# A change to a kernel

A Trainium2 kernel in raw Bass for eight cores. Each change is traced through the code before it is run; then its result is given, and at the end why.

## The inputs

The reference program's inputs, by name, type and shape, before any split over the cores:

~~~text
L0_attn_x: float32 [4, 1024, 128]
L0_attn_Wq: float32 [128, 128]
L0_attn_Wk: float32 [128, 128]
L0_attn_Wv: float32 [128, 128]
L0_attn_Wo: float32 [128, 128]
L0_attn_bo: float32 [128]
L0_attn_rel_emb: float32 [17]
L0_ffn_W_in: float32 [128, 128]
L0_ffn_b_in: float32 [128]
L0_ffn_W_gate: float32 [128, 8]
L0_ffn_b_gate: float32 [8]
L0_ffn_W1: float32 [8, 128, 512]
L0_ffn_b1: float32 [8, 512]
L0_ffn_W2: float32 [8, 512, 128]
L0_ffn_b2: float32 [8, 128]
L0_ffn_W_out: float32 [128, 128]
L0_ffn_b_out: float32 [128]
~~~

## The kernel

This version passes the check below. Parts that the changes do not touch are left out, as marked.

~~~python
from contextlib import ExitStack
from itertools import islice
import concourse.bass as bass
from concourse import mybir
F32 = mybir.dt.float32
BF16 = mybir.dt.bfloat16
I32 = mybir.dt.int32
ALU = mybir.AluOpType
ACT = mybir.ActivationFunctionType
AXX = mybir.AxisListType.X
P = 128
CORES = 8
BATCH = 4
SEQ = 1024
TILES = SEQ // P
QS = TILES // 2
CHUNK = 512
TPC = CHUNK // P
EXPERTS = 8
HID = 512
HT = HID // P
# ... lines 22 to 33 left out
NEWTON_STEPS = 3
MASKED = -1e30
LOWEST = -3e38
# ... lines 37 to 43 left out
K1, K1_ALL = columns(("ident", P), ("qlo", 1), ("klo", 1), ("klo0", 1), ("qbias", 1),
# ... lines 45 to 47 left out
K1_FIRST, P1_FIRST = K1["shift"].start, P1["w_out"].start
P2, P2_ALL = columns(("bo", P), ("rel", CLIP + 1), ("wv", P),
                     ("wq", GROUPS * P), ("wk", GROUPS * P), ("wo", GROUPS * P))
def consts(padded):
# ... lines 52 to 55 left out
    c[:, K1["ident"]] = np.eye(P)
    c[p, K1["shift"].start + 160 + p] = 1.0
    c[:, K1["neg"]] = np.where(p[None, :] > p[:, None], MASKED, 0.0)
    c[:, K1["qlo"]] = (1.0 * (r == 26) - ((r >= HD) & (r < 2 * HD)))[:, None]
    c[:, K1["qbias"]] = 1.0 * (r == 26)[:, None]
    klo = 1.0 * ((r == 24) | (r == 25)) - ((r >= 2 * HD) & (r < 3 * HD))
    c[:, K1["klo"]] = klo[:, None]
    c[:, K1["klo0"]] = (klo + (MASKED if padded else 0.0) * (r == 26))[:, None]
    c[:, K1["kbias"]] = 1.0 * ((r >= 24) & (r <= 26))[:, None]
    c[:, K1["pad"]] = 1.0 if padded else 0.0
    c[:, K1["order"]] = EXPERTS - np.arange(EXPERTS)
    c[p, K1["head"].start + p // 32] = 1.0
    return c
def build(nc, x, k1, p1, p2, w1, w2, out):
    ctx = ExitStack()
    with ctx:
        def sb(name, shape, dt=F32):
            return ctx.enter_context(nc.sbuf_tensor(name, shape, dt))
        def sem(name):
            return ctx.enter_context(nc.semaphore(name))
        PS = ctx.enter_context(nc.psum_tensor("PS", [P, 8, CHUNK], F32))
        bank = [PS[:, i, :] for i in range(8)]
        X = sb("X", [P, TILES, P])
        c1, par1, par2 = sb("c1", [P, K1_ALL]), sb("par1", [P, P1_ALL]), sb("par2", [P, P2_ALL])
        ident, shift, neg, order = (c1[:, K1[n]] for n in ("ident", "shift", "neg", "order"))
# ... lines 81 to 86 left out
        weights = sb("weights", [P, 4, W_PART], BF16)
        w1_hi, w1_lo = (weights[:, k, :].rearrange("p (e h) -> p e h", e=EXPERTS) for k in (0, 1))
        w2_hi, w2_lo = (weights[:, k, :].rearrange("p (e t d) -> p e t d", e=EXPERTS, t=HT) for k in (2, 3))
        stage_km = sb("stage_km", [P, 2 * W_PART])
# ... lines 91 to 93 left out
        ident_bf, neg_bf = sb("ident_bf", [P, P], BF16), sb("neg_bf", [P, P], BF16)
        b2o, b2_hi, b2_lo = sb("b2o", [PAIR, P]), sb("b2_hi", [PAIR, P], BF16), sb("b2_lo", [PAIR, P], BF16)
        bn, mv = sb("bn", [P, TILES, 6]), sb("mv", [P, TILES, 2])
        rstd, var_eps, newton = sb("rstd", [P, TILES]), sb("var_eps", [P, TILES]), sb("newton", [P, TILES])
        xn = sb("xn", [P, TILES, P])
        t_hi, t_lo = sb("t_hi", [P, SEQ], BF16), sb("t_lo", [P, SEQ], BF16)
        xnT, h32 = sb("xnT", [P, 2, CHUNK]), sb("h32", [P, 2, CHUNK])
        shared = sb("shared", [P, (EXPERTS + HT) * CHUNK])
# ... lines 102 to 110 left out
        mid32 = part_of_shared(2, HT, CHUNK)
        mid_hi, mid_lo = sb("mid_hi", [P, 2, HT, CHUNK], BF16), sb("mid_lo", [P, 2, HT, CHUNK], BF16)
        routeT = sb("routeT", [PAIR, CHUNK], BF16)
        route_pair = sb("route_pair", [P, TILES, PAIR], BF16)
        logits, oh1, oh2, rtmp, route = (sb(n, [P, TILES, EXPERTS]) for n in ("logits", "oh1", "oh2", "rtmp", "route"))
        top1, top2, rt1, rt2 = (sb(n, [P, TILES]) for n in ("top1", "top2", "rt1", "rt2"))
        wq_sc = sb("wq_sc", [P, 2, GROUPS * P])
        wa_hi, wa_lo = sb("wa_hi", [P, 3, GROUPS, P], BF16), sb("wa_lo", [P, 3, GROUPS, P], BF16)
        wv_hi, wv_lo = sb("wv_hi", [P, P], BF16), sb("wv_lo", [P, P], BF16)
        A, A0 = sb("A", [P, BAND]), sb("A0", [P, BAND])
        sq_far, rel_diff, keep = sb("sq_far", [P, 1]), sb("rel_diff", [P, CLIP]), sb("keep", [P, 1])
        msk, m2 = sb("msk", [P, P]), sb("m2", [P, P])
# ... lines 123 to 129 stand in the diff
        RING = 4
        shared_at[0] = 0
        T = part_of_shared(RING, 4, BAND)
        cs, turned = part_of_shared(2, CHUNK), part_of_shared(CHUNK)
        mxp = sb("mxp", [P, RING, 4, 3])
        M4 = sb("M4", [P, RING, P], BF16)
        nmax, nmr = sb("nmax", [P, RING, 4]), sb("nmr", [P, RING, 4])
        PT = sb("PT", [P, RING, 4, P])
        rec = sb("rec", [P, 4 * QS])
# ... lines 139 to 152 left out
        s_scale, s_scaled, s_ahi, s_aw = (sem("attention_" + n) for n in ("scale", "scaled", "hi", "weights_ready"))
        s_out = sem("stored")
        s_last_tile = [sem(f"last_tile{t}_full") for t in range(2)]
        s_last_added = [sem(f"last_tile{t}_added") for t in range(2)]
        s_guess, s_root = sem("root_guessed"), sem("root_ready")
        s_root_chain, s_root_step = sem("root_chain"), sem("root_step")
        def ffn_semaphores(n):
            return {s: sem(f"ffn{n}_{s}") for s in (
                "xn_ready", "tr_full", "xnT_ready", "h_full", "hi_ready", "h32_ready", "lo_ready", "lg_full",
                "lg_ready", "rt_d", "rt_e", "route_ready", "rT_full", "rT_ready", "b2_full", "b2_added",
                "up_full", "mid32_ready", "hi_act", "hi_dve", "lo_dve", "lo_pool", "dn_full", "added")}
# ... lines 164 to 170 stand in the diff
        b_free = [sem(f"attn_b_free{u}") for u in range(2)]
        block = ctx.enter_context(nc.Block())
        chain = [0]
        def gap(dve, ins):
            chain[0] += 1
            count = chain[0]
            ins.then_inc(s_vc, 1)
            yield
            dve.wait_ge(s_vc, count)
        def advance(steps, n):
            for _ in range(n):
                next(steps, None)
        def finish(steps):
            for _ in steps:
                pass
        reader = {3: None, 4: None, 5: None, 6: None, 7: None}
        def wait_bank(pe, b):
            if reader[b] is not None:
                pe.wait_ge(*reader[b])
        BLANKS = (26, 4, 2)
        BLANKS_BEHIND = {1: 5, 2: 4, 3: 4}
        def pe_blank(pe, times):
            blank = route_pair[:].rearrange("p t e -> p (t e)")
            for _ in range(times):
                pe.matmul(bank[3][:, 0:TILES * PAIR], blank[:, 0:P], blank, start=True, stop=True)
        def dve_layer_norm(dve, t0, tiles, xn_ready, root_by_pool=False, step=1):
            ts = slice(t0, t0 + step * (tiles - 1) + 1, step)
            for t in range(t0, t0 + step * tiles, step):
                ins = dve.bn_stats(bn[:, t, :], X[:, t, :])
            yield from gap(dve, ins)
            for t in range(t0, t0 + step * tiles, step):
                ins = dve.bn_aggr(mv[:, t, :], bn[:, t, :])
            yield from gap(dve, ins)
            yield from gap(dve, dve.tensor_scalar(var_eps[:, ts], mv[:, ts, 1], LN_EPS, None, ALU.add))
            guess = dve.tensor_scalar(rstd[:].bitcast(I32)[:, ts], var_eps[:].bitcast(I32)[:, ts], -0.5, ROOT_GUESS,
                                      ALU.mult, ALU.add)
            if root_by_pool:
                guess.then_inc(s_guess, 1)
                yield
# ... lines 210 to 221 stand in the diff
                yield
        def pool_root(pool, n, c):
            ts = tiles_of(n, c)
            pool.wait_ge(s_guess, 1)
            for step in range(NEWTON_STEPS):
                pool.tensor_tensor(newton[:, ts], rstd[:, ts], rstd[:, ts], ALU.mult).then_inc(s_root_chain, 1)
                pool.wait_ge(s_root_chain, 3 * step + 1)
                pool.tensor_tensor(newton[:, ts], newton[:, ts], var_eps[:, ts], ALU.mult).then_inc(s_root_chain, 1)
                pool.wait_ge(s_root_chain, 3 * step + 2)
                pool.tensor_scalar(newton[:, ts], newton[:, ts], -0.5, 1.5, ALU.mult, ALU.add).then_inc(s_root_chain, 1)
                pool.wait_ge(s_root_chain, 3 * step + 3)
                ins = pool.tensor_tensor(rstd[:, ts], rstd[:, ts], newton[:, ts], ALU.mult)
                ins.then_inc(s_root if step == NEWTON_STEPS - 1 else s_root_step, 1)
                if step < NEWTON_STEPS - 1:
                    pool.wait_ge(s_root_step, step + 1)
        def pe_transpose_tiles(pe, b, t0, tiles, xn_ready, seen, tr_full, step=1):
            wait_bank(pe, b)
            for k in range(tiles):
                pe.wait_ge(xn_ready, seen + k + 1)
                ins = pe.matmul(bank[b][:, P * k:P * (k + 1)], xn[:, t0 + step * k, :], ident, start=(k == 0), stop=True,
                                is_transpose=True, skip_group_check=True)
# ... lines 243 to 249 left out
        def act_w1_hi_of(act, e):
            act.wait_ge(s_st1_first if e == 0 else s_st1[0], 16)
            act.activation(weights[:, 0, expert(e)], stage[:, 0, expert(e)], ACT.Identity).then_inc(s_hi, 1)
        def act_w1_hi(act, k):
            act.wait_ge(s_st1[k], 16)
            act.activation(weights[:, 0, piece(k)], stage[:, 0, piece(k)], ACT.Identity).then_inc(s_hi, EPP)
# ... lines 256 to 265 left out
        def pe_fold(pe, e):
# ... lines 267 to 272 left out
            for ht in range(HT):
                ins = pe.matmul(bank[b][:, P * ht:P * (ht + 1)], w2_turned[:, e, ht, :], w_out, start=(ht == 0),
                                stop=True, skip_group_check=True)
            ins.then_inc(s_fold, 1)
            reader[b] = (s_lo2, e + 1)
        def act_fold(act, e):
            act.wait_ge(s_fold, e + 1)
            act.activation(w2_hi[:, e, :, :].rearrange("p t d -> p (t d)"), bank[fold_bank(e)], ACT.Identity,
                           scale=0.5).then_inc(s_hi2, 1)
        def dve_fold(dve, e):
            dve.wait_ge(s_hi2, e + 1)
            dve.scalar_tensor_tensor(out=w2_lo[:, e, :, :].rearrange("p t d -> p (t d)"), in0=bank[fold_bank(e)],
                                     scalar=0.5, in1=w2_hi[:, e, :, :].rearrange("p t d -> p (t d)"),
                                     op0=ALU.mult, op1=ALU.subtract).then_inc(s_lo2, 1)
        B2_BANK = 5
        def pe_fold_bias(pe):
# ... lines 289 to 291 left out
            reader[B2_BANK] = (s_b2sum, 1)
        def act_fold_bias(act):
            act.wait_ge(s_b2sum, 1)
            act.activation(b2_hi[:], b2o[:], ACT.Identity, scale=0.5).then_inc(s_b2hi, 1)
        def dve_fold_bias(dve):
            dve.wait_ge(s_b2full, 1)
            dve.tensor_tensor(b2o[:], bank[B2_BANK][0:PAIR, 0:P], b_out[0:PAIR, :], ALU.add).then_inc(s_b2sum, 1)
        def dve_fold_bias_lo(dve):
            dve.wait_ge(s_b2hi, 1)
            dve.scalar_tensor_tensor(out=b2_lo[:], in0=b2o[:], scalar=0.5, in1=b2_hi[:],
                                     op0=ALU.mult, op1=ALU.subtract).then_inc(s_b2, 1)
# ... lines 303 to 314 left out
        def normed(n, c):
            return sum(tiles for _, tiles in CHUNKS[n][:c + 1])
# ... lines 317 to 325 left out
        def buffer_columns(n, q):
            width = CHUNK // (MID_BUFFERS[n] // 2)
# ... lines 328 to 334 left out
        def wait_part(engine, n, kind, q, k):
            column = {"hi": 2, "lo": 3}[kind]
            who = PARTS[n][k][column]
            mine = [i for i, part in enumerate(PARTS[n]) if part[column] == who]
            engine.wait_ge(F[n][f"{kind}_{who}"], q * len(mine) + mine.index(k) + 1)
        def pe_ffn_transposes(pe, n, c):
# ... lines 341 to 343 left out
            reader[b] = (F[n]["xnT_ready"], c + 1)
        def pe_ffn_hidden(pe, n, c):
# ... lines 346 to 350 left out
            reader[b] = (F[n]["h32_ready"], c + 1)
        def pe_ffn_gate(pe, n, c):
# ... lines 353 to 355 left out
            for k in range(CHUNKS[n][c][1]):
                ins = pe.matmul(bank[b][:, EXPERTS * k:EXPERTS * (k + 1)], h32[:, c, P * k:P * (k + 1)],
                                w_gate, start=(k == 0), stop=True, skip_group_check=True)
            ins.then_inc(F[n]["lg_full"], 1)
            reader[b] = (F[n]["lg_ready"], c + 1)
        def ffn_pe(pe, n):
            f, CH = F[n], len(CHUNKS[n])
            def route_rows(c):
# ... lines 364 to 368 left out
                for k in range(tiles):
                    ins = pe.matmul(bank[7][0:PAIR, P * k:P * (k + 1)], route_pair[:, t0 + step_of(n, c) * k, :], ident_bf[:],
                                    start=(k == 0), stop=True, skip_group_check=True)
                ins.then_inc(f["rT_full"], 1)
                reader[7] = (f["rT_ready"], c + 1)
# ... lines 374 to 414 left out
            def last_down(c, e):
                q = c * EXPERTS + e
                hi, lo = mid_of(mid_hi, n, q, 0, HT), mid_of(mid_lo, n, q, 0, HT)
                for k in range(len(PARTS[n])):
                    wait_part(pe, n, "hi", q, k)
                    wait_part(pe, n, "lo", q, k)
                for t in range(CHUNKS[n][c][1]):
                    wait_bank(pe, 6 + t)
                    o, cols = bank[6 + t][:, P * t:P * (t + 1)], slice(P * t, P * (t + 1))
                    for ht in range(HT):
# ... lines 425 to 427 left out
                        ins = pe.matmul(o, m_l, w2_hi[:, e, ht, :], start=False, stop=(ht == HT - 1),
                                        skip_group_check=True)
                    ins.then_inc(s_last_tile[t], 1)
            def down(c, e):
# ... lines 432 to 435 left out
                hi, lo = mid_of(mid_hi, n, q, 0, HT), mid_of(mid_lo, n, q, 0, HT)
# ... lines 437 to 439 left out
                for k, (first, last, _, _) in enumerate(PARTS[n]):
                    wait_part(pe, n, "hi", q, k)
                    wait_part(pe, n, "lo", q, k)
                    for ht in range(first, last):
                        for t in range(CHUNKS[n][c][1]):
                            o, cols = bank[4 + s][:, P * t:P * (t + 1)], slice(P * t, P * (t + 1))
                            m_h, m_l = hi[:, ht, cols], lo[:, ht, cols]
                            pe.matmul(o, m_h, w2_hi[:, e, ht, :], start=(ht == 0 and t == 0), stop=False,
                                      skip_group_check=True)
                            pe.matmul(o, m_h, w2_lo[:, e, ht, :], start=False, stop=False, skip_group_check=True)
                            ins = pe.matmul(o, m_l, w2_hi[:, e, ht, :], start=False, stop=(ht == HT - 1),
                                            skip_group_check=True)
# ... lines 452 to 498 left out
        def act_ffn_transposed(act, n, c):
            act.wait_ge(F[n]["tr_full"], c + 1)
            act.activation(xnT[:, c, 0:width_of(n, c)], bank[INPUT_BANKS[n, c][0]][:, 0:width_of(n, c)],
                           ACT.Identity).then_inc(F[n]["xnT_ready"], 1)
        def act_ffn_hidden_hi(act, n, c):
            act.wait_ge(F[n]["h32_ready"], c + 1)
            act.activation(t_hi[:, tokens_of(n, c)], h32[:, c, 0:width_of(n, c)],
                           ACT.Identity).then_inc(F[n]["hi_ready"], 1)
# ... lines 507 to 510 left out
        def act_route_exp(act, n, c):
            ts = tiles_of(n, c)
            act.wait_ge(F[n]["rt_d"], c + 1)
            act.activation(rt2[:, ts], rt1[:, ts], ACT.Exp).then_inc(F[n]["rt_e"], 1)
        def ffn_act(act, n):
            f, CH = F[n], len(CHUNKS[n])
            def route_copy(c):
                act.wait_ge(f["rT_full"], c + 1)
                act.activation(routeT[:, 0:width_of(n, c)], bank[7][0:PAIR, 0:width_of(n, c)],
                               ACT.Identity).then_inc(f["rT_ready"], 1)
# ... lines 521 to 529 left out
            for c in range(CH):
                for e in range(EXPERTS):
# ... lines 532 to 536 left out
                    if (n, c, e) == (1, 0, 3):
                        act.wait_ge(s_k2, 16)
                        act.activation(neg_bf[:], neg, ACT.Identity).then_inc(s_bf, 1)
# ... lines 540 to 551 left out
                    for k, (first, last, hi_by, _) in enumerate(PARTS[n]):
# ... lines 553 to 561 left out
                        if n == 2 and hi_by == "act":
                            act.wait_ge(f["mid32_ready"], q * HT + last)
                            act.activation(mid_of(mid_hi, n, q, first, last), units_of(n, c, q, first, last),
                                           ACT.Identity).then_inc(f["hi_act"], 1)
# ... lines 566 to 587 left out
        def dve_ffn_hidden(dve, n, c):
            dve.wait_ge(F[n]["h_full"], c + 1)
            dve.tensor_scalar(h32[:, c, 0:width_of(n, c)], bank[INPUT_BANKS[n, c][1]][:, 0:width_of(n, c)], b_in, None,
                              ALU.add).then_inc(F[n]["h32_ready"], 1)
# ... lines 592 to 601 left out
        def dve_ffn_gate(dve, n, c):
            tiles = CHUNKS[n][c][1]
            dve.wait_ge(F[n]["lg_full"], c + 1)
            dve.tensor_tensor(logits[:, tiles_of(n, c), :],
                              bank[INPUT_BANKS[n, c][2]][:, 0:tiles * EXPERTS].rearrange("p (t e) -> p t e", t=tiles),
                              b_gate.unsqueeze(1).to_broadcast([P, tiles, EXPERTS]),
                              ALU.add).then_inc(F[n]["lg_ready"], 1)
# ... lines 609 to 616 left out
        def route_weights(dve, n, c):
            ts = tiles_of(n, c)
# ... lines 619 to 640 left out
        def ffn_dve(dve, n):
            f, CH = F[n], len(CHUNKS[n])
            def parts(c, e, between, n_between):
# ... lines 644 to 646 left out
                for k, (first, last, hi_by, lo_by) in enumerate(PARTS[n]):
                    hi, lo = mid_of(mid_hi, n, q, first, last), mid_of(mid_lo, n, q, first, last)
                    units = units_of(n, c, q, first, last)
                    if hi_by == "dve":
                        dve.wait_ge(f["mid32_ready"], q * HT + last)
                        dve.tensor_copy(hi, units).then_inc(f["hi_dve"], 1)
                        advance(between, n_between)
                    if lo_by == "dve":
                        wait_part(dve, n, "hi", q, k)
                        dve.tensor_tensor(lo, units, hi, ALU.subtract).then_inc(f["lo_dve"], 1)
                        advance(between, n_between)
            def add(c, e):
                q, (t0, tiles) = c * EXPERTS + e, CHUNKS[n][c]
                if (n, c, e) == (2, 1, EXPERTS - 1):
                    dve.wait_ge(f["added"], q)
                    for k in range(tiles):
                        t = t0 + step_of(n, c) * k
                        dve.wait_ge(s_last_tile[k], 1)
                        dve.scalar_tensor_tensor(out=X[:, t, :], in0=bank[6 + k][:, P * k:P * (k + 1)],
                                                 scalar=route[:, t, e:e + 1], in1=X[:, t, :],
                                                 op0=ALU.mult, op1=ALU.add).then_inc(s_last_added[k], 1)
# ... lines 668 to 671 left out
                for k in range(tiles):
                    t = t0 + step_of(n, c) * k
                    ins = dve.scalar_tensor_tensor(out=X[:, t, :], in0=bank[4 + e % 2][:, P * k:P * (k + 1)],
                                                   scalar=route[:, t, e:e + 1], in1=X[:, t, :],
                                                   op0=ALU.mult, op1=ALU.add)
                ins.then_inc(f["added"], 1)
            def add_bias(c, e):
# ... lines 679 to 682 left out
                dve.tensor_tensor(Xc, bank[6][:, 0:P * tiles].rearrange("p (t d) -> p t d", t=tiles), Xc,
                                  ALU.add).then_inc(f["b2_added"], 1)
# ... lines 685 to 697 left out
            for c in range(CH):
                for e in range(EXPERTS):
# ... lines 700 to 724 left out
                    else:
                        if (c, e) == (0, 2):
                            dve.wait_ge(a["x_added"], LAST_BLOCK + 1)
                            norm = dve_layer_norm(dve, *CHUNKS[2][1], F[2]["xn_ready"], root_by_pool=True, step=step_of(2, 1))
# ... lines 729 to 752 left out
                    if (n, c) == (1, 1):
                        if e == 4:
                            attn_dve_input(dve, 0)
                        if e >= 5:
                            attn_dve_project(dve, 2 * (e - 5))
                    behind = c * EXPERTS + e - DOWN_LAG[n]
                    if behind >= 0:
                        add(*divmod(behind, EXPERTS))
                    if e == ROUTE_AT[n, c] + 1:
                        add_bias(c, e)
                    if (n, c) == (1, 1) and e >= 5:
                        attn_dve_project(dve, 2 * (e - 5) + 1)
            for behind in range(CH * EXPERTS - DOWN_LAG[n], CH * EXPERTS):
                add(*divmod(behind, EXPERTS))
# ... lines 767 to 775 left out
        def dve_band(dve):
            dve.wait_ge(s_p2, 16)
            dve.wait_ge(s_k2, 16)
            yield from gap(dve, dve.tensor_scalar(rel_diff[:], rel[:, 0:CLIP], rel[:, CLIP:CLIP + 1], None,
                                                  ALU.subtract))
            yield from gap(dve, dve.memset(A[:], 0.0))
            for dist in range(CLIP):
                yield from gap(dve, dve.scalar_tensor_tensor(out=A[:, EDGE:], in0=shift[:, 144 + dist:144 + dist + P + CLIP],
                                                             scalar=rel_diff[:, dist:dist + 1], in1=A[:, EDGE:],
                                                             op0=ALU.mult, op1=ALU.add))
            yield from gap(dve, dve.tensor_scalar(A[:], A[:], rel[:, CLIP:CLIP + 1], None, ALU.add))
            dve.tensor_scalar(msk[:], neg, 0.0, None, ALU.is_lt)
            yield from gap(dve, dve.tensor_scalar(m2[:], A[:, P:], -1.0, 1.0, ALU.mult, ALU.add))
            yield from gap(dve, dve.tensor_tensor(m2[:], m2[:], msk[:], ALU.mult))
            yield from gap(dve, dve.tensor_tensor(A[:, P:], A[:, P:], m2[:], ALU.add))
            dve.tensor_copy(A0[:, P:], A[:, P:])
            yield from gap(dve, dve.tensor_scalar(keep[:], c1[:, K1["pad"]], -1.0, 1.0, ALU.mult, ALU.add))
            yield from gap(dve, dve.tensor_scalar(A0[:, 0:P], A[:, 0:P], keep[:], c1[:, K1["pad"]],
                                                  ALU.mult, ALU.add))
        def attention_weight(i):
            return (wq_sc[:, 0, :], wq_sc[:, 1, :], wk)[i]
        def wa_flat(w, i):
            return w[:, i, :, :].rearrange("p g c -> p (g c)")
        def act_attention_weights(act, step):
            if step == 0:
# ... lines 801 to 806 stand in the diff
                act.activation(wq_sc[:, 0, :], wq, ACT.Identity, scale=sq_far[:]).then_inc(s_scaled, 1)
            elif step == 1:
                act.wait_ge(s_scaled, 1)
                act.activation(wa_flat(wa_hi, 0), attention_weight(0), ACT.Identity)
                act.activation(wa_flat(wa_hi, 1), attention_weight(1), ACT.Identity)
            else:
                act.activation(wa_flat(wa_hi, 2), attention_weight(2), ACT.Identity)
                act.activation(wv_hi[:], wv, ACT.Identity).then_inc(s_ahi, 1)
# ... lines 815 to 822 left out
        PROJ = []
        LOWERED = GROUPS - 1
        for g in range(LOWERED):
            PROJ += [(KEY_ODD, g), (FAR, g), (NEAR, g)]
        EVEN = len(PROJ)
        PROJ += [(KEY_EVEN, g) for g in range(GROUPS)]
        LATE = EVEN + 2
        BEHIND = range(6, EVEN)
        KEYS = [i for i, (what, _) in enumerate(PROJ) if what in (KEY_EVEN, KEY_ODD)]
        PROJ_BANKS = (7, 6, 7, 6, 7, 6, 7, 4, 5, 7, 4, 6, 5)
        def proj_bank(i):
            return PROJ_BANKS[i]
        ATTN_INPUT_BANK = (7, 6)
        def attn_pe_input(pe, chunk):
            b = ATTN_INPUT_BANK[chunk]
            pe_transpose_tiles(pe, b, TPC * chunk, TPC, a["xn_ready"], TPC * chunk, a["tr_full"])
            reader[b] = (a["lo_ready"], chunk + 1)
        def attn_act_input(act, chunk):
            act.wait_ge(a["tr_full"], chunk + 1)
            act.activation(t_hi[:, CHUNK * chunk:CHUNK * (chunk + 1)], bank[ATTN_INPUT_BANK[chunk]],
                           ACT.Identity).then_inc(a["hi_ready"], 1)
        def attn_dve_input(dve, chunk):
            cols = slice(CHUNK * chunk, CHUNK * (chunk + 1))
# ... lines 846 to 848 left out
        def attn_pe_project(pe, i):
            what, g = PROJ[i]
            chunk = 1 if what == KEY_EVEN else 0
            cols = slice(CHUNK * chunk, CHUNK * (chunk + 1))
            w = {FAR: 0, NEAR: 1}.get(what, 2)
            b = proj_bank(i)
            if i in (0, EVEN):
                pe.wait_ge(a["hi_ready"], chunk + 1)
                pe.wait_ge(s_aw, 1)
            wait_bank(pe, b)
            pe.matmul(bank[b], wa_hi[:, w, g, :], t_hi[:, cols], start=True, stop=False)
            pe.matmul(bank[b], wa_lo[:, w, g, :], t_hi[:, cols], start=False, stop=False)
# ... lines 861 to 867 stand in the diff
            pe.matmul(bank[k], wa_hi[:, w, LOWERED, :], t_hi[:, 0:CHUNK], start=True, stop=False)
            pe.matmul(bank[k], wa_lo[:, w, LOWERED, :], t_hi[:, 0:CHUNK], start=False, stop=False)
            pe.matmul(bank[k], wa_hi[:, w, LOWERED, :], t_lo[:, 0:CHUNK], start=False,
                      stop=True).then_inc(a["ip_full"], 1)
        def attn_act_hi_in_place(act, k):
            act.wait_ge(a["ip_full"], k + 1)
            bias = c1[:, K1["kbias" if IN_PLACE[k][0] == KEY_ODD else "qbias"]]
            act.activation(ip_hi[:, k, :], bank[k], ACT.Identity, bias=bias).then_inc(a["ip_hi"], 1)
        def attn_pe_lower_in_place(pe, k):
            pe.wait_ge(a["ip_hi"], k + 1)
# ... lines 878 to 883 stand in the diff
            act.activation(dst, bank[k], ACT.Identity).then_inc(a["ip_done"], 1)
        def attn_act_project(act, i):
            act.wait_ge(a["pr_full"], i + 1)
            if i >= PBUF:
                act.wait_ge(a["pr_done"], i + 1 - PBUF)
            bias = c1[:, K1["qbias" if PROJ[i][0] in (FAR, NEAR) else "kbias"]]
            act.activation(pr_hi[:, i % PBUF, :], bank[proj_bank(i)], ACT.Identity, bias=bias).then_inc(a["pr_hi"], 1)
        def keys_full(i):
            what, g = PROJ[i]
            return Kfull[int(what == KEY_EVEN)][:, g, :]
        def attn_dve_project(dve, i):
            what, g = PROJ[i]
            dve.wait_ge(a["pr_hi"], i + 1)
            src, hi = bank[proj_bank(i)], pr_hi[:, i % PBUF, :]
            if what in (FAR, NEAR):
                dst = QF[:, g, :] if what == FAR else QB[:, g, :]
                dve.scalar_tensor_tensor(out=dst, in0=hi, scalar=c1[:, K1["qlo"]], in1=src,
                                         op0=ALU.mult, op1=ALU.add).then_inc(a["pr_done"], 1)
                return
            lo = 0
            if what == KEY_EVEN:
                lo = P
                dve.scalar_tensor_tensor(out=keys_full(i)[:, 0:P], in0=hi[:, 0:P], scalar=c1[:, K1["klo0"]],
                                         in1=src[:, 0:P], op0=ALU.mult, op1=ALU.add)
            dve.scalar_tensor_tensor(out=keys_full(i)[:, lo:], in0=hi[:, lo:], scalar=c1[:, K1["klo"]],
                                     in1=src[:, lo:], op0=ALU.mult, op1=ALU.add).then_inc(a["pr_done"], 1)
        def key_place(what, g, j):
            return KM[:, g, j, :].rearrange("p (s two k) -> p s two k", two=2, k=P)[:, :, int(what == KEY_ODD), :]
        def attn_pool_keys(pool, i, first=0, last=4):
# ... lines 913 to 919 stand in the diff
                                         head.unsqueeze(2).to_broadcast([P, QS, P]), ALU.mult)
            if last == 4:
                ins.then_inc(a["k_ready"], 1)
        def attn_pool_keys_in_place(pool):
            pool.wait_ge(a["ip_done"], 1)
            pool.wait_ge(a["k_first"], 1)
            for j in range(4):
                head = c1[:, K1["head"].start + j:K1["head"].start + j + 1]
                ins = pool.tensor_tensor(key_place(KEY_ODD, LOWERED, j),
                                         Kfull[0][:, LOWERED, :].rearrange("p (s k) -> p s k", k=P),
# ... lines 930 to 936 stand in the diff
                                     scale=head)
            if last == 4:
                ins.then_inc(ready, 1)
        def attn_dve_keys(dve, i):
            dve.wait_ge(s_lo, EXPERTS - 1)
            dve.wait_ge(s_lo2, EXPERTS)
            dve.wait_ge(a["pr_done"], i + 1)
            for j in range(4):
                head = c1[:, K1["head"].start + j:K1["head"].start + j + 1]
                ins = dve.tensor_scalar(key_place(*PROJ[i], j), keys_full(i).rearrange("p (s k) -> p s k", k=P),
                                        head, None, ALU.mult)
            ins.then_inc(a["k_first"], 1)
        def value_bank(r):
            return (3, 7)[r]
        def attn_pe_values(pe, r):
            wait_bank(pe, value_bank(r))
            for k in range(TPC):
                tok = slice(P * (TPC * r + k), P * (TPC * r + k + 1))
                o = bank[value_bank(r)][:, P * k:P * (k + 1)]
                pe.matmul(o, t_hi[:, tok], wv_hi[:], start=(k == 0), stop=False, skip_group_check=True)
                pe.matmul(o, t_hi[:, tok], wv_lo[:], start=False, stop=False, skip_group_check=True)
                ins = pe.matmul(o, t_lo[:, tok], wv_hi[:], start=False, stop=True, skip_group_check=True)
            ins.then_inc(a["v_full"], 1)
            reader[value_bank(r)] = (a["v_ready"], r + 1)
        def attn_act_values(act, r):
            act.wait_ge(a["v_full"], r + 1)
            if r == 0:
                act.wait_ge(s_one, 1)
            act.activation(vaug[:, TPC * r:TPC * (r + 1), :, 0:HD].rearrange("p t h d -> p (t h) d"),
                           bank[value_bank(r)].rearrange("p (th d) -> p th d", d=HD), ACT.Identity).then_inc(a["v_ready"], 1)
# ... lines 967 to 971 left out
        def far_steps(s):
            far = 2 * P * s
            if far + BAND <= CHUNK:
                return [(0, far, True)]
            return [(0, CHUNK, False), (CHUNK, far, True)]
        def far_pieces(s):
            return sum(k1_ > k0 for k0, k1_, _ in far_steps(s))
        HALVES = [(t, n, u) for t, (g, s) in enumerate(STAGES) for n in range(len(far_steps(s))) for u in range(2)]
        UNITS = [(t, kt) for t, (g, s) in enumerate(STAGES) for kt in range(2 * s + 2)]
        def lowered_by(t):
            return sum(s > 0 for _, s in STAGES[:t + 1])
        last_unit = [max(i for i, (t, _) in enumerate(UNITS) if t == st) for st in range(len(STAGES))]
# ... lines 984 to 988 left out
        def attention_events():
# ... lines 990 to 1017 left out
            late = None
# ... lines 1019 to 1021 left out
            while k <= len(HALVES) or ready or lowered is not None or lower is not None or small or late or norm or route:
# ... lines 1023 to 1027 left out
                if lowered is not None:
                    ready.extend(i for i, (st, _) in enumerate(UNITS) if st == lowered)
                    lowered = None
                began, read, reads_late = units_done, None, None
                if late is None and lower is None and small and (small[0][0] <= k or k > len(HALVES)):
                    _, step, g = small.pop(0)
                    reads_late = (step, g)
                while credit >= 1 and ready:
                    unit()
                    credit -= 1
                    if lower is not None and late is None:
                        read, lowered, lower = ("MA", lower), lower, None
                        ev.append(("MP", lowered))
                if lower is not None and late is None:
# ... lines 1042 to 1049 left out
                if late or read:
                    ev.append(late or read)
# ... lines 1052 to 1054 left out
                if late == ("FGD", 0):
# ... lines 1056 to 1061 left out
                if late == ("OD", LAST_BLOCK // 2):
                    norm = NORM_ROUNDS
                late = (reads[reads_late[0]], reads_late[1]) if reads_late else None
# ... lines 1065 to 1070 left out
        def block_bank(w):
            return 6 if w == LAST_BLOCK else 7
        def pe_event(pe, kind, i):
            if kind == "B":
                t, n, u = HALVES[i]
                g, s = STAGES[t]
                if i == 0:
                    pe.wait_ge(a["ip_done"], len(IN_PLACE))
                if i == 1:
                    wait_bank(pe, value_bank(0))
                if t % 2 == 0 and 2 * t < len(STAGES) and n == 0 and u == 0:
                    pe.wait_ge(a["pr_done"], EVEN + g + 1)
                    pe.wait_ge(a["k_ready"], g + 1 if g < LOWERED else GROUPS + 1)
                    if g < LOWERED:
                        pe.wait_ge(a[("k_first", "k_second", "k_third")[g]], 1)
                if i >= 2:
                    pe.wait_ge(b_free[u], i // 2)
                k0, k1_, band = far_steps(s)[n]
                far = k1_ - k0
                qs = slice(P * s, P * (s + 1))
                for j in (2 * u, 2 * u + 1):
                    if band:
                        pe.matmul(bank[j][:, far + P:far + BAND], ident_bf[:], neg_bf[:],
                                  start=True, stop=False, skip_group_check=True)
                    if far:
                        ins = pe.matmul(bank[j][:, 0:far], QF[:, g, qs], KM[:, g, j, k0:k1_],
                                        start=not band, stop=True, skip_group_check=True)
                    if band:
                        ins = pe.matmul(bank[j][:, far:far + BAND], QB[:, g, qs], KM[:, g, j, k1_:k1_ + BAND],
                                        start=False, stop=True, skip_group_check=True)
                ins.then_inc(b_full[u], 1)
                for k in range(BLANKS_BEHIND.get(i, 0)):
                    if k == 0:
                        wait_bank(pe, 7)
                    pe.matmul(bank[7], ident_bf[:], t_hi[:, 0:CHUNK], start=True, stop=True)
            elif kind == "MP":
# ... lines 1107 to 1110 left out
                pe.wait_ge(a["m4_ready"], n)
                wait_bank(pe, 7)
                pe.matmul(bank[7][:, 0:P], ident_bf[:], QF[:, g, P * s:P * (s + 1)], start=True, stop=False,
                          skip_group_check=True)
                pe.matmul(bank[7][:, 0:P], M4[:, i % RING, :], ident_bf[:], start=False, stop=True,
                          skip_group_check=True).then_inc(a["mt_full"], 1)
                reader[7] = (a["mt_done"], n)
            elif kind == "S":
# ... lines 1119 to 1121 left out
                if kt == 0 and s:
                    pe.wait_ge(a["mt_done"], lowered_by(t))
                wait_bank(pe, 4 + i % 2)
                if kt == 2 * s:
                    pe.wait_ge(a["td_ready"], t + 1)
                for j in range(4):
                    o = slice(P * j, P * (j + 1))
                    if kt >= 2 * s:
                        ins = pe.matmul(bk[:, o], T[:, t % RING, j, P * (kt - 2 * s):P * (kt - 2 * s + 1)], ident,
                                        start=(j == 0), stop=True, is_transpose=True, skip_group_check=True)
                    else:
                        ins = pe.matmul(bk[:, o], KM[:, g, j, P * kt:P * (kt + 1)], QF[:, g, P * s:P * (s + 1)],
                                        start=(j == 0), stop=True, skip_group_check=True)
                ins.then_inc(a["s_full"], 1)
                reader[4 + i % 2] = (a["exp_done"], i + 1)
            elif kind == "PV":
# ... lines 1138 to 1140 left out
                if i == 0:
                    pe.wait_ge(a["v_ready"], 2)
# ... lines 1143 to 1146 left out
                for j in range(4):
                    ins = pe.matmul(bank[6][32 * j:32 * (j + 1), o], vaug[:, (1 - kt % 2) * QS + kt // 2, 4 * g + j, :],
                                    PT[:, i % RING, j, :], start=(kt == 0), stop=(kt == 2 * s + 1),
                                    skip_group_check=True)
                ins.then_inc(a["pv_done"], 1)
                reader[6] = (a["cs_ready"], t // QS + 1)
            elif kind == "O":
# ... lines 1154 to 1156 left out
                slots = sorted({s for _, _, s in block_steps(i)})
                for k, g, s in block_steps(i):
                    o = slice(P * slots.index(s), P * (slots.index(s) + 1))
                    ins = pe.matmul(bank[b][:, o], ctxn[:, P * k:P * (k + 1)], wo[:, g, :], start=(k == 0),
                                    stop=(k >= QS // 2), skip_group_check=True)
                ins.then_inc(a["o_full"], 1)
                reader[b] = (a["x_added"], i + 1)
# ... lines 1164 to 1169 left out
        def act_event(act, kind, i):
            if kind == "S":
                if i >= RING:
                    act.wait_ge(a["pv_done"], i + 1 - RING)
                act.wait_ge(a["s_full"], i + 1)
                act.activation(PT[:, i % RING, :, :], bank[4 + i % 2].rearrange("p (j q) -> p j q", j=4),
                               ACT.Exp).then_inc(a["exp_done"], 1)
            elif kind == "MA":
# ... lines 1178 to 1180 left out
                act.wait_ge(a["mt_full"], lowered_by(i))
                act.activation(QF[:, g, P * s:P * (s + 1)], bank[7][:, 0:P], ACT.Identity).then_inc(a["mt_done"], 1)
            elif kind == "CS":
# ... lines 1184 to 1186 left out
                act.activation(cs[:, i % 2, :], bank[6], ACT.Identity).then_inc(a["cs_ready"], 1)
# ... lines 1188 to 1193 left out
            elif kind == "M" and i in (1, 2):
                attn_act_keys(act, EVEN + 2, a["k_third"], 2 * i - 2, 2 * i)
        def pool_event(pool, kind, i):
            if kind == "M":
                r = i % RING
                m4v = M4[:, r, :].rearrange("p (j r) -> p j r", r=32)
                pool.wait_ge(a["nmax_ready"], i + 1)
                if i >= RING:
                    pool.wait_ge(a["s_full"], last_unit[i - RING] + 1)
                lowest = nmax
                if STAGES[i][1]:
                    n, lowest = lowered_by(i), nmr
                    pool.tensor_copy(m4v[:, :, 24], nmax[:, r, :]).then_inc(a["m_chain"], 1)
                    pool.wait_ge(a["m_chain"], n)
                    pool.tensor_tensor(m4v[:, :, 25], nmax[:, r, :], m4v[:, :, 24], ALU.subtract).then_inc(a["m4_ready"], 1)
                    pool.wait_ge(a["m4_ready"], n)
                    pool.tensor_tensor(nmr[:, r, :], m4v[:, :, 24], m4v[:, :, 25], ALU.add).then_inc(a["nm_ready"], 1)
                    pool.wait_ge(a["nm_ready"], n)
                pool.tensor_tensor(T[:, r, :, :], T[:, r, :, :],
                                   lowest[:, r, :].unsqueeze(2).to_broadcast([P, 4, BAND]),
                                   ALU.add).then_inc(a["td_ready"], 1)
                if i < 4:
                    attn_pool_keys(pool, KEYS[-1], i, i + 1)
                if i == 4:
                    pool.wait_ge(a["xn_ready"], TPC)
                    pool.tensor_tensor(X[:, 0:QS, :], X[:, 0:QS, :], bo.unsqueeze(1).to_broadcast([P, QS, P]),
                                       ALU.add).then_inc(a["x_biased"], 1)
        first_route = route_weights(nc.vector, 2, 0)
        first_norm = dve_layer_norm(nc.vector, *CHUNKS[2][0], F[2]["xn_ready"], step=step_of(2, 0))
        def normalise(dve, i):
            blocks = turned.rearrange("p (c r) -> p c r", r=32)
            dve.wait_ge(a["cs_ready"], i + 1)
            yield from gap(dve, dve.transpose(turned, cs[:, i % 2, :]))
            yield from gap(dve, dve.reciprocal(rec[:], blocks[:, :, HD]))
            yield from gap(dve, dve.tensor_tensor(blocks[:, :, 0:HD], blocks[:, :, 0:HD],
                                                  rec[:].unsqueeze(2).to_broadcast([P, 4 * QS, HD]), ALU.mult))
# ... lines 1230 to 1232 left out
        def dve_event(dve, kind, i):
            if kind == "R":
# ... lines 1235 to 1246 left out
                if t >= RING:
                    dve.wait_ge(a["s_full"], last_unit[t - RING] + 1)
# ... lines 1249 to 1251 left out
                for j in (2 * u, 2 * u + 1):
                    ins = dve.tensor_tensor_reduce(out=T[:, r, j, :], in0=bank[j][:, far:far + BAND], in1=a_[:],
                                                   scale=1.0, scalar=LOWEST, op0=ALU.mult, op1=ALU.max,
                                                   accum_out=mxp[:, r, j, 2:3])
                ins.then_inc(b_free[u], 1)
            elif kind == "M":
                g, s = STAGES[i]
                r = i % RING
                steps = sum(len(far_steps(STAGES[t][1])) for t in range(i + 1))
                for u in range(2):
# ... lines 1262 to 1270 stand in the diff
                dve.wait_ge(a["o_full"], i + 1)
                if i:
                    dve.wait_ge(a["x_added"], i)
                else:
                    dve.wait_ge(a["x_biased"], 1)
                slots = sorted({s for _, _, s in block_steps(i)})
                Xq = X[:, slots[0]:slots[-1] + 1:slots[-1] - slots[0], :]
                dve.tensor_tensor(Xq, bank[block_bank(i)][:, 0:P * len(slots)].rearrange("p (t d) -> p t d", d=P), Xq,
                                  ALU.add).then_inc(a["x_added"], 1)
# ... lines 1280 to 1293 left out
            elif kind == "FGD":
                dve_ffn_hidden_lo(dve, 2, 0)
                dve_ffn_gate(dve, 2, 0)
        def attention_pe(pe):
            attn_pe_values(pe, 0)
            for k in range(len(IN_PLACE)):
                attn_pe_lower_in_place(pe, k)
            attn_pe_input(pe, 1)
# ... lines 1302 to 1307 stand in the diff
            attn_act_in_place(act, 0)
            attn_act_in_place(act, 1)
            attn_act_input(act, 1)
            attn_act_in_place(act, 2)
            attn_act_project(act, EVEN)
            attn_act_project(act, EVEN + 1)
            attn_act_values(act, 0)
# ... lines 1315 to 1320 stand in the diff
        def attention_dve(dve):
            dve.wait_ge(F[1]["added"], 2 * EXPERTS)
            finish(dve_layer_norm(dve, TPC, TPC, a["xn_ready"]))
            for i in BEHIND:
                if i == BEHIND[-1]:
                    attn_dve_input(dve, 1)
                attn_dve_project(dve, i)
            for i in range(EVEN, LATE):
                attn_dve_project(dve, i)
                if i == EVEN:
# ... lines 1331 to 1340 left out
        def _(sp):
# ... lines 1342 to 1349 left out
            sp.dma_start(c1[:, 0:K1_FIRST], k1[:, 0:K1_FIRST]).then_inc(s_k1, 16)
# ... lines 1351 to 1362 left out
            sp.dma_start(c1[:, K1_FIRST:K1_ALL], k1[:, K1_FIRST:K1_ALL]).then_inc(s_k2, 16)
# ... lines 1364 to 1376 left out
        def _(pool):
# ... lines 1378 to 1386 left out
        def _(dve):
# ... lines 1388 to 1391 left out
        def _(act):
# ... lines 1393 to 1396 left out
        def _(pe):
# ... lines 1398 to 1400 left out
def kernel(**inputs):
    import numpy as np
    import concourse.bacc as bacc
    from concourse.bass_utils import run_bass_kernel_spmd
# ... lines 1405 to 1444 left out
~~~

## The check

Each version is built for the chip and then run in the instruction-level simulator with its race detector on. The run must end, and the outputs must be finite and agree with the reference within bounds. A version can fail by a data race, a semaphore race, a deadlock, NaN or inf, wrong values, a read of memory that it has not written, or a refusal by the build. The simulator fills memory that was never written with NaN and refuses most reads of bytes that still belong to an earlier tile. The race detector takes semaphore waits and drains, with what follows from them, as order. Queue order serves between TensorE's matmuls and transposes, except in the row-tile case below; on another engine it does not order a compute instruction's write after an earlier compute instruction's read, whatever the distance. It also counts as data races, when nothing orders them, two engines on one PSUM bank and 32-partition quadrant, reads included; two matmuls from different row tiles of one tiling mode into one bank and quadrant; and two Pool instructions in which different Q7 cores both read or both write the same 16 partitions, the cores being counted from each operand's start partition. A wait on an engine's compute instruction covers its earlier compute instructions. Most reads of SBUF or PSUM bytes last written under another tensor's name are refused, padding included.

## Change 1, to the kernel above

~~~diff
--- before.py
+++ after.py
@@ -123,7 +123,7 @@
         vaug = sb("vaug", [P, TILES, HEADS, 32])
         QF, QB = sb("QF", [P, GROUPS, CHUNK], BF16), sb("QB", [P, GROUPS, CHUNK], BF16)
         ip_hi = mid_lo[:, 0, 0:3, :]
-        low_rows = sb("low_rows", [P, 2, P], BF16)
+        low_rows = sb("low_rows", [P, 3, P], BF16)
         PBUF = 3
         pr_hi = sb("pr_hi", [P, PBUF, CHUNK], BF16)
         Kfull = [sb("Kfull", [P, GROUPS, CHUNK], BF16), mid_hi[:, 0, :, :]]
@@ -164,7 +164,7 @@
         F = {1: ffn_semaphores(1), 2: ffn_semaphores(2)}
         a = {s_: sem("attn_" + s_) for s_ in (
             "xn_ready", "tr_full", "hi_ready", "lo_ready", "x_biased", "pr_full", "pr_hi", "pr_done", "k_ready",
-            "k_first", "k_second", "k_third", "ip_full", "ip_hi", "ip_low", "ip_done", "v_full", "v_ready", "nmax_ready", "m_chain", "m4_ready", "nm_ready", "mt_full", "mt_done", "td_ready", "s_full",
+            "k_first", "k_second", "k_third", "ip_full", "ip_hi", "ip_low", "ip_done", "late_low", "late_done", "v_full", "v_ready", "nmax_ready", "m_chain", "m4_ready", "nm_ready", "mt_full", "mt_done", "td_ready", "s_full",
             "exp_done", "pv_done", "cs_ready", "ctxn_ready",
             "o_full", "x_added")}
         b_full = [sem(f"attn_b_full{u}") for u in range(2)]
@@ -210,12 +210,18 @@
                 dve.wait_ge(s_root, 1)
             else:
                 yield from gap(dve, guess)
-            for _ in range(0 if root_by_pool else NEWTON_STEPS):
-                yield from gap(dve, dve.scalar_tensor_tensor(out=newton[:, ts], in0=rstd[:, ts], scalar=-0.5, in1=rstd[:, ts],
-                                                   op0=ALU.mult, op1=ALU.mult))
-                yield from gap(dve, dve.tensor_tensor(newton[:, ts], newton[:, ts], var_eps[:, ts], ALU.mult))
-                yield from gap(dve, dve.scalar_tensor_tensor(out=rstd[:, ts], in0=newton[:, ts], scalar=1.5, in1=rstd[:, ts],
-                                                   op0=ALU.add, op1=ALU.mult))
+            if not root_by_pool:
+                y, x, h = rstd[:, ts], var_eps[:, ts], newton[:, ts]
+                yield from gap(dve, dve.tensor_tensor(h, y, y, ALU.mult))
+                yield from gap(dve, dve.tensor_tensor(h, h, x, ALU.mult))
+                yield from gap(dve, dve.scalar_tensor_tensor(out=h, in0=h, scalar=-10.0 / 3.0, in1=h,
+                                                             op0=ALU.add, op1=ALU.mult))
+                yield from gap(dve, dve.scalar_tensor_tensor(out=y, in0=h, scalar=5.0, in1=y, op0=ALU.add, op1=ALU.mult))
+                yield from gap(dve, dve.scalar_tensor_tensor(out=h, in0=y, scalar=-27.0 / 1024.0, in1=y,
+                                                             op0=ALU.mult, op1=ALU.mult))
+                yield from gap(dve, dve.tensor_tensor(h, h, x, ALU.mult))
+                yield from gap(dve, dve.scalar_tensor_tensor(out=y, in0=h, scalar=9.0 / 16.0, in1=y,
+                                                             op0=ALU.add, op1=ALU.mult))
             for t in range(t0, t0 + step * tiles, step):
                 dve.tensor_scalar(xn[:, t, :], X[:, t, :], mv[:, t, 0:1], rstd[:, t:t + 1],
                                   ALU.subtract, ALU.mult).then_inc(xn_ready, 1)
@@ -801,6 +807,7 @@
                 act.wait_ge(s_p2, 16)
                 act.activation(low_rows[:, 0, :], ident, ACT.Identity, scale=c1[:, K1["qlo"]])
                 act.activation(low_rows[:, 1, :], ident, ACT.Identity, scale=c1[:, K1["klo"]])
+                act.activation(low_rows[:, 2, :], ident, ACT.Identity, scale=c1[:, K1["klo0"]])
                 act.activation(sq_far[:], rel[:, CLIP:CLIP + 1], ACT.Identity, scale=SCALE).then_inc(s_scale, 1)
                 act.activation(wq_sc[:, 1, :], wq, ACT.Identity, scale=SCALE)
                 act.wait_ge(s_scale, 1)
@@ -861,7 +868,7 @@
             if i in (0, EVEN):
                 pe.wait_ge(a["lo_ready"], chunk + 1)
             pe.matmul(bank[b], wa_hi[:, w, g, :], t_lo[:, cols], start=False, stop=True).then_inc(a["pr_full"], 1)
-            reader[b] = (a["pr_done"], i + 1)
+            reader[b] = (a["pr_done"], i + 1) if i < LATE else (a["late_done"], i + 1 - LATE)
         IN_PLACE = ((KEY_ODD, 2), (FAR, 0), (NEAR, 1))
         def attn_pe_project_in_place(pe, k):
             w = IN_PLACE[k][1]
@@ -878,6 +885,15 @@
             rows = low_rows[:, int(IN_PLACE[k][0] == KEY_ODD), :]
             pe.matmul(bank[k], rows, ip_hi[:, k, :], start=False, stop=True,
                       skip_group_check=True).then_inc(a["ip_low"], 1)
+        def attn_pe_lower_late(pe, i):
+            pe.wait_ge(a["pr_hi"], i + 1)
+            b, hi = bank[proj_bank(i)], pr_hi[:, i % PBUF, :]
+            pe.matmul(b[:, 0:P], low_rows[:, 2, :], hi[:, 0:P], start=False, stop=True, skip_group_check=True)
+            pe.matmul(b[:, P:CHUNK], low_rows[:, 1, :], hi[:, P:CHUNK], start=False, stop=True,
+                      skip_group_check=True).then_inc(a["late_low"], 1)
+        def attn_act_late(act, i):
+            act.wait_ge(a["late_low"], i + 1 - LATE)
+            act.activation(keys_full(i), bank[proj_bank(i)], ACT.Identity).then_inc(a["late_done"], 1)
         def attn_act_in_place(act, k):
             act.wait_ge(a["ip_low"], k + 1)
             dst = (Kfull[0], QF, QB)[k][:, LOWERED, :]
@@ -913,7 +929,10 @@
             if i == KEYS[0]:
                 pool.wait_ge(s_lo, EXPERTS - 1)
                 pool.wait_ge(s_lo2, EXPERTS)
-            pool.wait_ge(a["pr_done"], i + 1)
+            if i < LATE:
+                pool.wait_ge(a["pr_done"], i + 1)
+            else:
+                pool.wait_ge(a["late_done"], i + 1 - LATE)
             for j in range(first, last):
                 head = c1[:, K1["head"].start + j:K1["head"].start + j + 1]
                 ins = pool.tensor_tensor(key_place(*PROJ[i], j), keys_full(i).rearrange("p (s k) -> p s k", k=P),
@@ -930,7 +949,10 @@
                                          head.unsqueeze(2).to_broadcast([P, QS, P]), ALU.mult)
             ins.then_inc(a["k_ready"], 1)
         def attn_act_keys(act, i, ready, first=0, last=4):
-            act.wait_ge(a["pr_done"], i + 1)
+            if i < LATE:
+                act.wait_ge(a["pr_done"], i + 1)
+            else:
+                act.wait_ge(a["late_done"], i + 1 - LATE)
             for j in range(first, last):
                 head = c1[:, K1["head"].start + j:K1["head"].start + j + 1]
                 ins = act.activation(key_place(*PROJ[i], j), keys_full(i).rearrange("p (s k) -> p s k", k=P), ACT.Identity,
@@ -1262,9 +1284,6 @@
                     dve.wait_ge(b_free[u], steps)
                 dve.tensor_reduce(nmax[:, r, :], mxp[:, r, :, 2 - far_pieces(s):], AXX, ALU.max,
                                   negate=True).then_inc(a["nmax_ready"], 1)
-                if i == 0:
-                    for late in range(LATE, len(PROJ)):
-                        attn_dve_project(dve, late)
             elif kind == "ND":
                 finish(normalise(dve, i))
             elif kind == "OD":
@@ -1302,6 +1321,8 @@
             for i in range(EVEN, len(PROJ)):
                 attn_pe_project(pe, i)
             attn_pe_values(pe, 1)
+            for i in range(LATE, len(PROJ)):
+                attn_pe_lower_late(pe, i)
             for kind, i in EVENTS:
                 pe_event(pe, kind, i)
         def attention_act(act):
@@ -1315,6 +1336,8 @@
             attn_act_project(act, EVEN + 2)
             attn_act_project(act, EVEN + 3)
             attn_act_values(act, 1)
+            attn_act_late(act, LATE)
+            attn_act_late(act, LATE + 1)
             attn_act_keys(act, EVEN + 1, a["k_second"])
             for kind, i in EVENTS:
                 act_event(act, kind, i)
~~~

### Trace

1. The hunks, in order.
- `low_rows` grows from 2 to 3 planes of [P, P] BF16, which is 256 more bytes per partition.
- Two semaphores are added, `late_low` and `late_done`.
- `dve_layer_norm`: three Newton rounds on `newton` and `rstd` (9 gaps) become 7 gapped instructions on `h`, `y`, `x`.
- `act_attention_weights` step 0: one more activation writes `low_rows[:, 2, :]` from `ident` scaled by `klo0`.
- `attn_pe_project`: `reader[b]` becomes `late_done` for `i >= LATE`.
- New `attn_pe_lower_late` and `attn_act_late`: PSUM banks `proj_bank(i)`, `pr_hi`, and `keys_full(i)`.
- `attn_pool_keys` and `attn_act_keys`: the `pr_done` wait becomes `late_done` for `i >= LATE`.
- `dve_event` "M": the loop `for late in range(LATE, len(PROJ))` with `attn_dve_project(dve, late)` is removed.
- `attention_pe` gains two late lowerings before `EVENTS`; `attention_act` gains two `attn_act_late` calls before `attn_act_keys(act, EVEN + 1, ...)`.

2. `low_rows`. Does plane 2 hold data before TensorE reads it? ACT writes it from `c1[:, K1["klo0"]]`. `K1` lists `klo0` ahead of `shift`, so it lies in `c1[:, 0:K1_FIRST]`, the same transfer that supplies `qlo` and `klo` for the two neighbouring lines. The reader waits `pr_hi >= i + 1`, an increment of a much later ACT instruction, and that wait covers ACT's earlier ones. The write is ordered. The -1e30 in row 26 is finite in BF16.

3. Layer norm arithmetic. With h = y²x, the third line gives h² - (10/3)h, and the fourth gives y1 = y(h² - (10/3)h + 5). That is 8/3 times the usual y(15 - 10h + 3h²)/8; call the latter z. Then -27/1024 · y1²x = -27/1024 · 64/9 · z²x = -(3/16)z²x. The last line gives (9/16 - (3/16)z²x)(8/3)z = z(1.5 - 0.5z²x), a Newton step. A guess off by about 3.5% becomes about 1e-4 after the cubic step and about 2e-8 after the Newton step. Each instruction is followed by `gap`, which waits for its own count on `s_vc`, so every read after write on VectorE has a semaphore. All three operands are FP32 in SBUF on partitions 0 to 127. Values and order hold. The Pool form still uses `NEWTON_STEPS` and is untouched.

4. Numbers of the projection list. `PROJ` is built with three entries for each g below `LOWERED = GROUPS - 1`, then `GROUPS` entries of `KEY_EVEN`. `PROJ_BANKS` has 13 entries, so 3(GROUPS - 1) + GROUPS = 13 gives GROUPS = 4. Hence LOWERED = 3, EVEN = 9, LATE = 11, `len(PROJ)` = 13. The late entries are i = 11 (g = 2, bank 6, slot 2) and i = 12 (g = 3, bank 5, slot 0).

5. PSUM in `attn_pe_lower_late`. Does anything reopen bank 6 or 5 between the projection and the lowering? Between them PE runs i = 12 and `attn_pe_values(pe, 1)`, on banks 5 and 7. So bank 6 keeps its bits after i = 11, and bank 5 after i = 12. The Trainium skill's PSUM page says that a matmul without `first_mm` adds where the bit is set, and that `last_mm` changes nothing; `start=False` therefore adds diag(klo0)·hi to columns 0:128 and diag(klo)·hi to columns 128:512. The old DVE form computed the same `hi * klo + src`. ACT's read for `pr_hi` is finished by `pe.wait_ge(a["pr_hi"], i + 1)`, so the bank is not shared at that time. The values match.

6. ACT side. `attn_act_project` for 11 and 12 waits `pr_done >= 9` and `>= 10`; DVE supplies 11, so both pass. `attn_act_values(act, 1)` waits `v_full`, which PE posts before its late lowerings. PE then waits `pr_hi >= 12` and `>= 13`, posted earlier on ACT's queue. `attn_act_late` waits `late_low` 1 and 2. No cycle arises there. It writes `Kfull[1]`, which is `mid_hi[:, 0]`; the FFN's PE readers precede `late_low` in PE order, and the lo parts read by other engines were awaited by PE through `wait_part`. Closed.

7. Consumers of the late keys. `attn_pool_keys(pool, KEYS[-1], i, i + 1)` has i = 12 and waits `late_done >= 2`; `attn_act_keys(act, EVEN + 2, ...)` waits `late_done >= 1`. Bank 6 and bank 5 readers are `(late_done, 1)` and `(late_done, 2)`. All are reached by the two `attn_act_late` calls.

8. Which waits still name `pr_done`? The only printed increments are in `attn_dve_project`, one per call. The printed calls are: i = 0 to 5 in `ffn_dve` (e = 5, 6, 7, two each), i = 6 to 8 in `BEHIND`, i = 9 and 10 in `range(EVEN, LATE)`. The removed loop supplied 11 and 12. The total falls from 13 to 11.

9. The wait in `pe_event` "B" is not in the diff:
`if t % 2 == 0 and 2 * t < len(STAGES) and n == 0 and u == 0:` followed by `pe.wait_ge(a["pr_done"], EVEN + g + 1)`.
The values are g = 0: 10; g = 1: 11; g = 2: 12; g = 3: 13. The first two are met. For g = 2 the wait needs 12 and the count stops at 11.

10. Is g = 2 really reached there? The definition of `STAGES` is left out. The same branch picks `("k_first", "k_second", "k_third")[g]` for `g < LOWERED` and `GROUPS + 1` otherwise, so it is the first-use gate of each of the four groups, and `k_third` is produced for group 2 alone (`attn_act_keys(act, EVEN + 2, a["k_third"], ...)`). Were there sixteen stages (4 groups by 4 slots), t = 0, 2, 4, 6 would give one gate per group. The printed lines point to g = 2 and g = 3 both meeting it.

11. Could the missing counts come from elsewhere? A left-out stretch stands in `attention_dve` under `if i == EVEN:`. In the earlier version i = 11 and 12 were issued by the removed loop, and the diff adds no other call, so an unchanged line would not supply them. Consequently PE stops at the first `B` of group 2. Without that `b_full`, DVE's reduction for the stage never comes, then Pool's `M` and ACT's `S` starve; the end is never reached.

12. Weighing. The arithmetic of step 3, the accumulation of step 5 and the orderings of steps 2, 6 and 7 hold, and no unordered access was found ahead of this point. The fault is certain on every schedule: PE waits `pr_done >= 12` while only 11 increments exist, since the late projections now post `late_done` and this wait was not moved with them. The forecast is a hang.

Verdict before the run: it deadlocks (chance of passing: 3 in 100).

### Result

The version deadlocked.

~~~text
DeadlockException: Deadlock detected!
simulate(): machine quiescent with 6 timeline(s) still parked — deadlock:
  Core 0: PE is stuck at I-3965 (EventSemaphore, just before kernel.py:1115): attn_pr_done (Sem200) is 11 and must be >= 12. Everything found on this core that adds to it has run; DVE I-857 (TensorScalarPtr, kernel.py:924) is the last in program order.
  Core 0: ACT is stuck at I-1867 (Activation, kernel.py:1197): attn_s_full (Sem220) is 10 and must be >= 11. PE I-3978 (Matmult, kernel.py:1155) would add 1, but comes 12 instructions after I-3965, where PE is stuck; 69 more instructions would add to it.
  Core 0: SP is stuck at I-71 (DMACopy, kernel.py:1392): ffn2_added (Sem192) is 0 and must be >= 8. DVE I-1223 (TensorScalarPtr, kernel.py:680) would add 1, but comes 250 instructions after I-907, where DVE is stuck; 14 more instructions would add to it.
  Core 0: PL is stuck at I-170 (EventSemaphore, just before kernel.py:1228): attn_nmax_ready (Sem213) is 4 and must be >= 5. DVE I-918 (TensorReduce, kernel.py:1285) would add 1, but comes 13 instructions after I-907, where DVE is stuck; 11 more instructions would add to it.
  Core 0: DVE is stuck at I-907 (EventSemaphore, just before kernel.py:1273): attn_b_full0 (Sem227) is 6 and must be >= 7. PE I-3972 (Matmult, kernel.py:1121) would add 1, but comes 7 instructions after I-3965, where PE is stuck; 17 more instructions would add to it.
~~~

## Trying a fix

Steps 8 and 9 found it: PE's I-3965 is the g = 2 gate, with attn_pr_done at 11 against 12; the ACT, Pool, DVE and SP waits follow from PE's stop. The gate needs late_done 1 for g = 2 and, likewise, 2 for g = 3.

~~~diff
--- before.py
+++ after.py
@@ -1102,5 +1102,8 @@
                     wait_bank(pe, value_bank(0))
                 if t % 2 == 0 and 2 * t < len(STAGES) and n == 0 and u == 0:
-                    pe.wait_ge(a["pr_done"], EVEN + g + 1)
+                    if EVEN + g < LATE:
+                        pe.wait_ge(a["pr_done"], EVEN + g + 1)
+                    else:
+                        pe.wait_ge(a["late_done"], EVEN + g + 1 - LATE)
                     pe.wait_ge(a["k_ready"], g + 1 if g < LOWERED else GROUPS + 1)
                     if g < LOWERED:
~~~

Groups 0 and 1 keep pr_done at 10 and 11; groups 2 and 3 wait for late_done at 1 and 2, both posted by ACT before its event loop. FAR and NEAR stay covered by group 0's earlier wait. The other printed pr_done waits ask for at most 11. No storage or count is added. What remains is a fault in later events or left-out lines that the deadlock hid, which seems unlikely. Chance of passing: 88 in 100.

The patched version passed the check.

The pass confirms that the retargeted gate lets the run finish with agreeing values; the patched version was not run on a chip. The patch cures the fault and keeps the whole change, giving up nothing. The new `late_done` waits add no order that the gate's next waits do not already require, since the printed producers of `k_third` and of group 3's last `k_ready` already wait for `late_done`. No other printed place needs mending.

## Why change 1 failed

The rule, that a semaphore wait passes only if enough increments exist, comes from the code and the message. Before the change, the removed loop on VectorE supplied the last two `pr_done` increments. The Trainium skill's page on debugging hangs lists unsatisfiable semaphore waits as a cause, so a chip would hang too (not run).

The trace in hindsight. The forecast was right, and by the real cause. Steps 8 and 9 decided it, and both hold.

Step 10 leaned on the left-out `STAGES`, and step 11 on left-out lines under `if i == EVEN:`. The message settles both. `nmax_ready` stands at 4 and PE is stuck on `pr_done` 12, so the row-maximum reductions of stages 0 to 3 had run and the group 2 gate stopped the fifth stage; and "Everything found on this core that adds to it has run" rules out a hidden increment.

The starvation in step 11 agrees with the stuck list for DVE and then Pool. ACT starves too, but its missing `s_full` would come from PE I-3978, 12 instructions behind the gate, so PE's own stop already holds it. The arithmetic and PSUM points of steps 3 and 5 are supported by the patched version's pass, in the simulator only.

To carry over. When work moves to another engine and its completion to a new semaphore, search every wait on the old semaphore, unchanged functions included, and compare each threshold with the increments that remain.
